# A change to a kernel

A Trainium2 kernel in Tile. Each change is traced through the code before it is run; then its result is given, and at the end why.

## The inputs

From the reference program:

~~~python
kernel_name = 'mk_gnn_resnorm_d1_gnn_r8_6c7342'
_drawn_inputs = setup_inputs
def setup_inputs(seed: int=0):
    np.random.seed(seed)
    _w = jnp.asarray
    def _rec_inputs():
        import jax
        import jax.numpy as jnp
        _gk = jax.random.key(seed)
        x = -0.0005121 + 1.001 * jax.random.normal(jax.random.fold_in(_gk, 1), (12500, 64), jnp.float32)
        _s = jax.random.randint(jax.random.fold_in(_gk, 2), (100000,), 0, 12500, jnp.int32)
        _d = jax.random.randint(jax.random.fold_in(_gk, 3), (100000,), 0, 12500, jnp.int32)
        _loop = jnp.arange(12500, dtype=jnp.int32)
        src = jnp.concatenate([_s, _d, _loop])
        dst = jnp.concatenate([_d, _s, _loop])
        _o = jnp.argsort(dst, stable=True)
        src = src[_o]
        dst = dst[_o]
        edge_attr_32 = 0.000216709 + 1.00012 * jax.random.normal(jax.random.fold_in(_gk, 12), (212500, 32), jnp.float32)
        return (x, src, dst, edge_attr_32)
    x, src, dst, edge_attr_32 = _rec_inputs()
    def _L0_gnn_setup():
        import jax, jax.numpy as jnp
        import numpy as np
        N_NODES = 6250
        N_EDGES = 100000
        D_NODE = 64
        D_EDGE = 32
        D_HID = 128
        def _mlp(x, W1, b1, W2, b2):
            return jax.nn.relu(x @ W1 + b1) @ W2 + b2
        key = jax.random.key(seed)
        ks = jax.random.split(key, 12)
        inp = {'nodes': jax.random.normal(ks[0], (N_NODES, D_NODE), dtype=jnp.float32), 'row': jax.random.randint(ks[1], (N_EDGES,), 0, N_NODES, dtype=jnp.int32), 'col': jax.random.randint(ks[2], (N_EDGES,), 0, N_NODES, dtype=jnp.int32), 'edge_features': jax.random.normal(ks[3], (N_EDGES, D_EDGE), dtype=jnp.float32)}
        d_in_msg = 2 * D_NODE + D_EDGE
        inp['mW1'] = jax.random.normal(ks[4], (d_in_msg, D_HID), dtype=jnp.float32) / np.sqrt(d_in_msg)
        inp['mb1'] = jnp.zeros((D_HID,), dtype=jnp.float32)
        inp['mW2'] = jax.random.normal(ks[5], (D_HID, D_NODE), dtype=jnp.float32) / np.sqrt(D_HID)
        inp['mb2'] = jnp.zeros((D_NODE,), dtype=jnp.float32)
        d_in_upd = 2 * D_NODE
        inp['uW1'] = jax.random.normal(ks[6], (d_in_upd, D_HID), dtype=jnp.float32) / np.sqrt(d_in_upd)
        inp['ub1'] = jnp.zeros((D_HID,), dtype=jnp.float32)
        inp['uW2'] = jax.random.normal(ks[7], (D_HID, D_NODE), dtype=jnp.float32) / np.sqrt(D_HID)
        inp['ub2'] = jnp.zeros((D_NODE,), dtype=jnp.float32)
        return inp
    _L0_gnn_all = _L0_gnn_setup()
    _L0_gnn_in = {k: v for k, v in _L0_gnn_all.items() if k in ('mW1', 'mb1', 'mW2', 'mb2', 'uW1', 'ub1', 'uW2', 'ub2')}
    del _L0_gnn_all
    return {'x': x, 'src': src, 'dst': dst, 'edge_attr_32': edge_attr_32, 'L0_gnn_mW1': _L0_gnn_in['mW1'], 'L0_gnn_mb1': _L0_gnn_in['mb1'], 'L0_gnn_mW2': _L0_gnn_in['mW2'], 'L0_gnn_mb2': _L0_gnn_in['mb2'], 'L0_gnn_uW1': _L0_gnn_in['uW1'], 'L0_gnn_ub1': _L0_gnn_in['ub1'], 'L0_gnn_uW2': _L0_gnn_in['uW2'], 'L0_gnn_ub2': _L0_gnn_in['ub2']}
def setup_inputs(seed=0):
    import zlib
    import numpy as np
    out = dict(_drawn_inputs(seed))
    spreads = {'L0_gnn_mb1': (0.0, 0.1),
     'L0_gnn_mb2': (0.0, 0.1),
     'L0_gnn_ub1': (0.0, 0.437),
     'L0_gnn_ub2': (0.0, 0.358)}
    factors = {}
    for name, (base, spread) in spreads.items():
        noise = np.random.default_rng([zlib.crc32(name.encode()), seed]).standard_normal(out[name].shape)
        drawn = base * np.exp(spread * noise) if base else spread * noise
        out[name] = jnp.asarray(drawn.astype(out[name].dtype))
    for name, factor in factors.items():
        out[name] = (out[name] * factor).astype(out[name].dtype)
    return out
~~~

## The kernel

This version passes the check below.

~~~python
from contextlib import ExitStack
import numpy as np
import concourse.bass as bass
import concourse.tile as tile
from concourse import mybir
from concourse.masks import make_identity
from concourse._compat import with_exitstack
F32 = mybir.dt.float32
BF16 = mybir.dt.bfloat16
I32 = mybir.dt.int32
U8 = mybir.dt.uint8
AF = mybir.ActivationFunctionType
ALU = mybir.AluOpType
ET = mybir.EngineType
PSUM = bass.MemoryType.PSUM
DRAM = bass.MemoryType.DRAM
P = 128
N = 12500
E = 212500
D = 64
DE = 32
H = 128
EPS = 1e-5
W = 32
TG = 3
GE = TG * P
G = (E + GE - 1) // GE
SB = 4
AHEAD = 16
RING = AHEAD + 4
BLOCKS = 3
NW = 2 * SB
NH = 3
NT = (E + P - 1) // P
NP = N + 44
CH = 512
NEAR_NODES = 1024
BITS = 16
NEAR_GROUPS = 24
SHORT = 10
TIMES = 4
EVERY = 4
BEGIN = 18
VCOLS = 64
def tiles_of(g):
    n = min(GE, E - g * GE)
    return [min(P, n - j * P) for j in range((n + P - 1) // P)]
def plan():
    import math
    def least(g):
        q = min(1.0, g * GE / E)
        return g * GE * N / E - 6.0 * math.sqrt((E - N) * q * (1 - q)) * N / E - 6
    chunks, b = [], 0
    for e in [c * CH for c in range(1, N // CH + 1)] + [N]:
        n = e - b
        chunks.append((b, *((P, n // P) if n % P == 0 else (n // 2, 2)),
                       next((g for g in range(G) if least(g) >= e), G)))
        b = e
    return chunks
PLAN = plan()
class Own:
    def __init__(self, nc, ctx):
        def on(name, *shape, of=nc.sbuf_tensor):
            return ctx.enter_context(of(name, list(shape), F32)).ap()
        self.s = [on(f"own_s{i}", P, TG, D + W) for i in range(RING)]
        self.st = [on(f"own_st{i}", P, SB * GE) for i in range(BLOCKS)]
        self.wm = [on(f"own_wm{i}", P, H) for i in range(NW)]
        self.h = [on(f"own_h{i}", P, TG, H) for i in range(NH)]
        self.ident = on("own_ident", P, P)
        self.one = on("own_one", P, 1)
        self.at = (nc.sbuf_base + 31) // 32 * 32
        self.xc = on("own_xc", P, NP)
        self.ps = [[on(f"own_ps{i}{k}", P, 512, of=nc.psum_tensor) for k in range(3)]
                   for i in range(2)]
@with_exitstack
def ordered(ctx: ExitStack, tc: tile.TileContext, a, own, ok):
    nc = tc.nc
    x, out = a["x"], a["out"]
    const = ctx.enter_context(tc.tile_pool(name="const", bufs=1))
    xwp = ctx.enter_context(tc.tile_pool(name="xw", bufs=2))
    iop = ctx.enter_context(tc.tile_pool(name="iota_ps", bufs=1, space=PSUM))
    ups = ctx.enter_context(tc.tile_pool(name="upd_ps", bufs=1, space=PSUM))
    early = ctx.enter_context(ExitStack())
    temp = early.enter_context(tc.tile_pool(name="temp", bufs=1))
    ident, wm = own.ident, own.wm
    xc = own.xc[: D + 2]
    xc_bytes = own.xc.bitcast(U8)
    src_sb = const.tile([P, NT], I32, name="src_sb")
    first = AHEAD * TG
    nc.sync.dma_start(src_sb[:, :first], a["src"][:, :first])
    loads, places_by, copy_by, relu_by, sums_by, wm_by, turn_by = ({} for _ in range(7))
    efs_by, hidden_by = {}, {}
    columned = {g: i for i, g in enumerate(range(BEGIN + EVERY, G - SHORT, EVERY))}
    def after(first, *others):
        tc.declare_no_dep(first.ins, group="quiet", reason="waits for the last of a step")
        for i in others:
            tc.add_manual_dep(
                first.ins, i.ins.name,
                mybir.DependencyInfo(mybir.DependencyClass.Sync, mybir.DependencyReason.DATA),
                reason="the kernel's own rings",
            )
        return first
    def gather(g):
        s = own.s[g % RING]
        loads[g] = [
            nc.gpsimd.indirect_dma_start(
                out=s[:p, j, :D], out_offset=None, in_=x[:, :],
                in_offset=bass.IndirectOffsetOnAxis(
                    ap=src_sb[:p, g * TG + j : g * TG + j + 1], axis=0),
            )
            for j, p in enumerate(tiles_of(g)) if j or g not in columned
        ]
        for i in loads[g]:
            after(i, *([turn_by[g - RING]] if g >= RING else []))
    iota_i = const.tile([P, W], F32, name="iota_i")
    nc.gpsimd.iota(iota_i, pattern=[[1, W]], base=0, channel_multiplier=0,
                   allow_small_or_imprecise_dtypes=True)
    ident_t = const.tile([P, P], F32, name="ident_t")
    make_identity(nc, ident_t)
    for g in range(AHEAD):
        gather(g)
    ones = const.tile([P, P], F32, name="ones")
    nc.vector.memset(ones, 1.0)
    eps = const.tile([P, 1], F32, name="eps")
    nc.vector.memset(eps, EPS)
    zero = const.tile([P, NP // P], F32, name="zero")
    nc.vector.memset(zero, 0.0)
    nc.vector.tensor_copy(ident, ident_t)
    nc.vector.memset(own.one, 1.0)
    iota = iop.tile([P, W], F32, name="iota")
    nc.vector.tensor_copy(iota, iota_i)
    nc.vector.memset(xc[:, N:], 0.0)
    first_i = temp.tile([P, G], I32, name="first_i")
    nc.sync.dma_start(first_i, a["firsts"].to_broadcast([P, G]))
    dlc_i = temp.tile([P, G * TG], I32, name="dlc_i")
    nc.sync.dma_start(dlc_i, a["dst_cols"])
    nc.sync.dma_start(xc[D : D + 1, :].rearrange("o (p n) -> o p n", p=P), zero)
    nc.sync.dma_start(xc[D + 1 :, :].rearrange("o (p n) -> o p n", p=P), ones[:, : NP // P])
    w1b = const.tile([D + 2, H], F32, name="w1b")
    nc.vector.memset(w1b[D : D + 1, :], 0.0)
    nc.scalar.dma_start(w1b[:D, :], a["mW1"][D : 2 * D, :])
    nc.scalar.dma_start(w1b[D + 1 :, :], a["mb1"][None, :])
    nc.scalar.dma_start(xc[:D, :NEAR_NODES], a["xT"][:, :NEAR_NODES])
    wm_loads = [
        [nc.sync.dma_start(t[:D, :], a["mW1"][:D, :]),
         nc.sync.dma_start(t[D + W :, :], a["mW1"][2 * D :, :])] for t in wm
    ]
    def bit(k):
        nodes = [NEAR_NODES + (N - NEAR_NODES) * i // BITS for i in (k, k + 1)]
        tiles = [first + (NT - first) * i // BITS for i in (k, k + 1)]
        nc.sync.dma_start(src_sb[:, slice(*tiles)], a["src"][:, slice(*tiles)])
        nc.sync.dma_start(xc[:D, slice(*nodes)], a["xT"][:, slice(*nodes)])
    halves = [(0, G // 2), (G // 2, G)]
    firsts_f = [own.ps[0][k][:, : g1 - g0] for k, (g0, g1) in enumerate(halves)]
    for f, (g0, g1) in zip(firsts_f, halves):
        nc.vector.tensor_copy(f, first_i[:, g0:g1])
    high = temp.tile([1, G], F32, name="high")
    nc.vector.memset(high, float(N - 1))
    nc.vector.memset(high[:, :NEAR_GROUPS], float(NEAR_NODES - W))
    start_f = temp.tile([1, G], F32, name="start_f")
    for f, (g0, g1) in zip(firsts_f, halves):
        nc.vector.tensor_scalar(start_f[:, g0:g1], f[0:1, :], 0.0, None, ALU.max)
    nc.vector.tensor_tensor(start_f, start_f, high, ALU.min)
    start_i = const.tile([1, G], I32, name="start_i")
    nc.vector.tensor_copy(start_i, start_f)
    dlc = const.tile([P, G * TG], F32, name="dlc")
    nc.vector.tensor_copy(dlc, dlc_i)
    for f, (g0, g1) in zip(firsts_f, halves):
        part = dlc[:, g0 * TG : g1 * TG].rearrange("p (g j) -> p g j", j=TG)
        nc.vector.tensor_tensor(
            part, part, f.unsqueeze(2).to_broadcast([P, g1 - g0, TG]), ALU.subtract)
    w2t = const.tile([D, H], F32, name="w2t")
    nc.scalar.dma_start(w2t, a["mW2T"])
    b2 = const.tile([D, 1], F32, name="b2")
    nc.scalar.dma_start(b2, a["mb2"][:, None])
    u1s = const.tile([D, H], F32, name="u1s")
    nc.scalar.dma_start(u1s, a["uW1"][D:, :])
    ux = const.tile([D + 1, H], F32, name="ux")
    nc.scalar.dma_start(ux[:D, :], a["uW1"][:D, :])
    ub1 = const.tile([H, 1], F32, name="ub1")
    nc.scalar.dma_start(ub1, a["ub1"][:, None])
    u2 = const.tile([H, D], F32, name="u2")
    nc.scalar.dma_start(u2, a["uW2"])
    u2b = const.tile([P, D], F32, name="u2b")
    nc.scalar.dma_start(u2b, a["ub2"][None, :].to_broadcast([P, D]))
    wps = ups.tile([H, CH], F32, name="u_ps").rearrange("p (n h) -> p n h", n=4)
    nc.tensor.matmul(wps[:, 0], w2t, u1s, start=True, stop=True)
    nc.tensor.matmul(wps[0:1, 1], b2, u1s, start=True, stop=True)
    wc = const.tile([H, H], F32, name="wc")
    nc.vector.tensor_copy(wc, wps[:, 0])
    nc.vector.tensor_copy(ux[D : D + 1, :], wps[0:1, 1])
    off = temp.tile([P, G * TG], F32, name="off")
    valid = temp.tile([P, 2], F32, name="valid")
    nc.vector.tensor_scalar(off, dlc, 0.0, 0.0, ALU.is_ge, ALU.add, accum_out=valid[:, 0:1])
    nc.vector.tensor_scalar(off, dlc, W - 1.0, 0.0, ALU.is_le, ALU.add, accum_out=valid[:, 1:2])
    low = temp.tile([1, G], F32, name="low")
    opens = [0, *(closes for *_, closes in PLAN)]
    for (base, *_), g0, g1 in zip([*PLAN, (N,)], opens, [*opens[1:], G]):
        if g0 < g1:
            nc.vector.memset(low[:, g0:g1], float(base))
    wrong = temp.tile([1, 2, G], F32, name="wrong")
    nwrong = temp.tile([1, 1], F32, name="nwrong")
    for f, (g0, g1) in zip(firsts_f, halves):
        nc.vector.tensor_tensor(wrong[:, 0, g0:g1], f[0:1, :], low[:, g0:g1], ALU.is_lt)
        nc.vector.tensor_tensor(wrong[:, 1, g0:g1], f[0:1, :], high[:, g0:g1], ALU.is_gt)
    nc.vector.tensor_reduce(nwrong, wrong, mybir.AxisListType.XY, ALU.add)
    vps = ups.tile([H, CH], F32, name="u_ps")
    for i in range(2):
        nc.tensor.matmul(vps[0:1, 0:1], ones[:, 0:1], valid[:, i : i + 1], start=i == 0,
                         stop=i == 1)
    nv = temp.tile([1, 1], F32, name="nv")
    nc.vector.tensor_tensor(nv, vps[0:1, 0:1], nwrong, ALU.subtract)
    nc.vector.tensor_scalar(ok, nv, float(E + P * G * TG), None, ALU.is_equal)
    agg = const.tile([P, NP], F32, name="agg")
    nc.vector.memset(agg, 0.0)
    early.close()
    up = ctx.enter_context(tc.tile_pool(name="upd", bufs=2))
    ixp = ctx.enter_context(tc.tile_pool(name="index", bufs=3))
    starts, xws, indices, columns_by = {}, {}, {}, {}
    def inputs(b):
        if b * SB >= G:
            return
        c0, c1 = b * SB * GE, min(E, (b + 1) * SB * GE)
        efs_by[b] = nc.sync.dma_start(own.st[b % BLOCKS][D + W :, : c1 - c0], a["efT"][:, c0:c1])
        after(efs_by[b], *([hidden_by[(b - BLOCKS + 1) * SB - 1]] if b >= BLOCKS else []))
    def columns(g):
        t, c = own.st[g // SB % BLOCKS], (g % SB) * GE
        return t, c, sum(tiles_of(g))
    def places(b):
        g, n = b * SB, min(SB, G - b * SB)
        if n <= 0:
            return
        _, v = nc.values_load_multi_w_load_instructions(
            start_i[0:1, g : g + n], engines=[ET.DVE], min_val=0, max_val=N - 1,
            skip_runtime_bounds_check_because="they were clamped to the nodes on the chip",
        )
        xw = xwp.tile([D + 2, SB, W], F32, name="xw")
        for i in range(n):
            starts[g + i] = v[i]
            nc.vector.tensor_copy(xw[:, i, :], xc[:, bass.ds(v[i], W)])
        xws[b] = xw, n
    def windows(b, wp, own_bank=True):
        xw, n = xws.pop(b)
        did = nc.tensor.matmul(wp[: n * W, :], xw[:, :n, :], w1b, start=True, stop=True)
        def copies():
            for i in range(n):
                g = b * SB + i
                c = nc.vector.tensor_copy(wm[g % NW][D : D + W, :], wp[i * W : (i + 1) * W, :])
                after(c, *([did] if own_bank else []), *([hidden_by[g - NW]] if g >= NW else []))
                wm_by[g] = c
        return did, copies
    def onehot(g):
        if g >= G:
            return
        places_by[g] = nc.vector.tensor_tensor(
            own.s[g % RING][:, :, D:], iota.unsqueeze(1).to_broadcast([P, TG, W]),
            dlc[:, g * TG : (g + 1) * TG].unsqueeze(2).to_broadcast([P, TG, W]), ALU.is_equal,
        )
        after(places_by[g], *([sums_by[g - RING]] if g >= RING else []))
    def turn(g, ps):
        s = own.s[g % RING]
        xt = ps[0][: D + W, :GE]
        did = [
            nc.tensor.transpose(xt[:, j * P : j * P + p], s[:p, j, :], ident[:p, :p])
            for j, p in enumerate(tiles_of(g))
        ]
        def copy(step):
            t, c, n = columns(g)
            turn_by[g] = step
            whole = [(slice(D + W), slice(n))]
            apart = [(slice(D, D + W), slice(P)), (slice(D + W), slice(P, n))]
            copies = [
                after(nc.scalar.activation(t[r, c : c + n][:, m], xt[r, m], AF.Copy), step)
                for r, m in (apart if g in columned else whole)
            ]
            if g >= BLOCKS * SB:
                after(copies[0], hidden_by[g - BLOCKS * SB])
            copy_by[g] = copies
            return copies
        return did, [*loads.pop(g), places_by[g]], copy
    def hidden(g, ps):
        t, c, n = columns(g)
        sizes = tiles_of(g)
        pre = ps[1][:, : TG * H].rearrange("p (j h) -> p j h", h=H)
        did = [
            nc.tensor.matmul(pre[:p, j, :], t[:, c + j * P : c + j * P + p], wm[g % NW],
                             start=True, stop=True)
            for j, p in enumerate(sizes)
        ]
        needs = [*copy_by[g], *columns_by.get(g, {}).values(), wm_by[g], efs_by[g // SB],
                 *(wm_loads[g] if g < NW else ())]
        def relu(step):
            hidden_by[g] = step
            h = own.h[g % NH]
            if len(set(sizes)) == 1:
                relu_by[g] = [nc.scalar.activation(h, pre, AF.Relu)]
            else:
                relu_by[g] = [nc.scalar.activation(h[:p, j, :], pre[:p, j, :], AF.Relu)
                              for j, p in enumerate(sizes)]
            for i in relu_by[g]:
                after(i, step, *([sums_by[g - NH]] if g >= NH else []))
            return relu_by[g]
        return did, needs, relu
    def sums(g, ps):
        h, s = own.h[g % NH], own.s[g % RING]
        sizes = tiles_of(g)
        sg = ps[2][:, : TIMES * W].rearrange("p (t w) -> p t w", w=W)
        counted = ps[2][0:1, TIMES * W :][:, :W]
        did = []
        for j, p in enumerate(sizes):
            did.append(nc.tensor.matmul(
                sg, h[:p, j, :],
                s[:p, j, D:].unsqueeze(1).to_broadcast([p, TIMES, W]),
                start=j == 0, stop=j == len(sizes) - 1))
        for j, p in enumerate(sizes):
            did.append(nc.tensor.matmul(counted, own.one[:p], s[:p, j, D:],
                                        start=j == 0, stop=j == len(sizes) - 1))
        def add(step):
            sums_by[g] = step
            at = bass.ds(starts.pop(g), W)
            return [
                after(nc.vector.tensor_tensor(agg[:, at], sg[:, 0, :], agg[:, at], ALU.add), step),
                after(nc.vector.tensor_tensor(xc[D : D + 1, at], counted,
                                              xc[D : D + 1, at], ALU.add), step),
            ]
        return did, [*relu_by[g], *copy_by[g]], add
    def update(base, p, n):
        rows, q = slice(base, base + p * n), p * n
        def load():
            xin = up.tile([P, 4, D], F32, name="xin")
            nc.sync.dma_start(xin[:p, :n], x[rows, :].rearrange("(p n) d -> p n d", p=p))
            return xin
        def first(xin):
            u_ps = ups.tile([H, CH], F32, name="u_ps")
            nc.tensor.matmul(u_ps[:, :q], wc, agg[:, rows], start=True, stop=False)
            nc.tensor.matmul(u_ps[:, :q], ux, xc[: D + 1, rows], start=False, stop=True)
            u = up.tile([H, CH], F32, name="u")
            nc.scalar.activation(u[:, :q], u_ps[:, :q], AF.Relu, bias=ub1)
            nc.vector.tensor_tensor(xin[:p, :n], xin[:p, :n],
                                    u2b[:p].unsqueeze(1).to_broadcast([p, n, D]), ALU.add)
            return xin, u
        def second(xu):
            xin, u = xu
            o_ps = ups.tile([H, CH], F32, name="u_ps")[:, : 4 * D].rearrange(
                "p (n d) -> p n d", n=4)
            for k in range(n):
                nc.tensor.matmul(o_ps[:p, k], u[:, k:q:n], u2, start=True, stop=True)
            y = up.tile([P, 4, D], F32, name="y")
            nc.vector.tensor_tensor(y[:p, :n], o_ps[:p, :n], xin[:p, :n], ALU.add)
            stats = up.tile([P, 4, nc.vector.BN_STATS_DIM], F32, name="stats")
            mv = up.tile([P, 4, nc.vector.BN_AGGR_DIM], F32, name="mv")
            for k in range(n):
                nc.vector.bn_stats(stats[:p, k], y[:p, k])
                nc.vector.bn_aggr(mv[:p, k], stats[:p, k])
            rstd = up.tile([P, 4], F32, name="rstd")
            nc.scalar.activation(rstd[:p, :n], mv[:p, :n, 1], AF.Sqrt, bias=eps[:p])
            return y, mv, rstd
        def third(ymr):
            y, mv, rstd = ymr
            nc.vector.reciprocal(rstd[:p, :n], rstd[:p, :n])
            o = up.tile([P, 4, D], F32, name="o")
            for k in range(n):
                nc.vector.tensor_scalar(
                    o[:p, k], y[:p, k], mv[:p, k, 0:1], rstd[:p, k : k + 1],
                    ALU.subtract, ALU.mult,
                )
            nc.sync.dma_start(out[rows, :].rearrange("(p n) d -> p n d", p=p), o[:p, :n])
        return [load, first, second, third]
    def indexes(i):
        if i < len(columned):
            t = (BEGIN + (i + 1) * EVERY) * TG
            raw = ixp.tile([1, P], I32, name="raw")
            nc.sync.dma_start(raw, a["src_rows"][t : t + 1, :])
            indices[i] = raw, ixp.tile([1, P], I32, name="index")
    def addresses(i):
        if i < len(columned):
            raw, index = indices[i]
            nc.vector.tensor_scalar(index, raw, 4.0, float(own.at), ALU.mult, ALU.add)
    def fetch(k):
        i, n = divmod(k - BEGIN, EVERY)
        if not 0 <= i < len(columned):
            return
        if n == 0:
            indexes(i + 1)
        if n == EVERY - 1:
            addresses(i + 1)
        g = BEGIN + (i + 1) * EVERY
        t, first_c, _ = columns(g)
        to, by = t.bitcast(U8), columns_by.setdefault(g, {})
        for engine, b, e in ((ET.DVE, 0, VCOLS), (ET.Activation, VCOLS, P)):
            c0, c1 = (b + (e - b) // EVERY * m for m in (n, n + 1))
            _, v = nc.values_load_multi_w_load_instructions(
                indices[i][1][0:1, c0:c1], engines=[engine],
                min_val=own.at, max_val=own.at + 4 * (N - 1),
                skip_runtime_bounds_check_because="a source is one of the nodes",
            )
            for c, at in zip(range(c0, c1), v):
                o = to[:D, 4 * (first_c + c) : 4 * (first_c + c + 1)]
                x_at = xc_bytes[:D, bass.ds(at - own.at, 4)]
                if engine == ET.DVE:
                    by[engine] = nc.vector.tensor_copy(o, x_at)
                else:
                    by[engine] = nc.scalar.activation(o, x_at, AF.Copy)
                after(by[engine], *([hidden_by[g - BLOCKS * SB]] if n == 0 and c == b else []))
    waiting = [(closes, update(base, p, n)) for base, p, n, closes in PLAN]
    now = []
    def step_update(g):
        nonlocal now
        if not now and waiting and waiting[0][0] <= g:
            steps = waiting.pop(0)[1]
            now = [steps[0](), *steps[1:]]
        elif now:
            got = now[1](now[0])
            now = [got, *now[2:]] if len(now) > 2 else []
    users = {part: [[], []] for part in (turn, hidden, sums)}
    def step(*work):
        parts, used = [], []
        for part, g in work:
            ps, old = own.ps[g % 2], users[part][g % 2]
            parts.append((part, g, *part(g, ps)))
            used += old
        did = [i for p in parts for i in p[2]]
        after(did[0], *used, *(i for p in parts for i in p[3]))
        copies = None
        for part, g, *_ in parts:
            if part is sums:
                for b in [b for b in xws if (b - 1) * SB <= g][:1]:
                    last, copies = windows(b, own.ps[g % 2][2][:, (TIMES + 1) * W :][:, :H])
                    did.append(last)
        for i in did[:-1]:
            tc.no_tile_sem_insts.add(i.ins.name)
            tc.add_to_no_dep_group("quiet", i.ins)
        for part, g, _, _, follow in parts:
            if part is sums:
                step_update(g)
            users[part][g % 2] = follow(did[-1])
            if part is sums and copies:
                copies()
                users[part][g % 2] += [wm_by[b * SB + i] for i in range(min(SB, G - b * SB))]
    inputs(0)
    inputs(1)
    places(0)
    windows(0, ups.tile([H, CH], F32, name="u_ps")[:, :H], False)[1]()
    onehot(0)
    onehot(1)
    indexes(0)
    addresses(0)
    made = summed = 0
    for k in range(G):
        if k < BITS:
            bit(k)
        if k % SB == 2:
            inputs(k // SB + 2)
        if k % SB == 1:
            places(k // SB + 1)
        if k < G - SHORT:
            step((turn, k), *([(hidden, k - 2)] if k > 1 else []),
                 *([(sums, k - 4)] if k > 3 else []))
            made, summed = max(0, k - 1), max(0, k - 3)
        else:
            step((turn, k))
            for _ in range(2):
                if summed < made:
                    step((sums, summed))
                    summed += 1
            for _ in range(2):
                if made <= k:
                    step((hidden, made))
                    made += 1
        onehot(k + 2)
        fetch(k)
        if k + AHEAD < G:
            gather(k + AHEAD)
    while summed < G:
        step((sums, summed))
        summed += 1
    while now or waiting:
        step_update(G)
R = 4
FULL = E // (P * R)
TAIL = E - FULL * R * P
LOAD = 4
NEAR = 3
ROWS = (N + P + P - 1) // P * P
SUMS = H + 1
CHUNKS = [(c * P * R, P, R) for c in range(N // (P * R))]
REST = N - len(CHUNKS) * P * R
CHUNKS.append((N - REST, REST // 2, 2))
assert REST % 2 == 0 and REST // 2 <= P and 0 < TAIL < P
@with_exitstack
def unordered(ctx: ExitStack, tc: tile.TileContext, a, own):
    nc = tc.nc
    x, out, src, dst = a["x"], a["out"], a["src"], a["dst_cols"]
    mW1, mb1, uW1 = a["mW1"], a["mb1"], a["uW1"]
    const = ctx.enter_context(tc.tile_pool(name="zconst", bufs=1))
    dram = ctx.enter_context(tc.tile_pool(name="zdram", bufs=1, space=DRAM))
    NF = FULL * R
    src_sb = const.tile([P, NF + 1], I32, name="zsrc_sb")
    nc.sync.dma_start(src_sb, src)
    dst_sb = const.tile([P, NF + 1], I32, name="zdst_sb")
    nc.scalar.dma_start(dst_sb, dst[:, : NF + 1])
    w1ab = const.tile([D + 1, 2, H], F32, name="w1ab")
    nc.sync.dma_start(w1ab[:D], mW1[0 : 2 * D, :].rearrange("(s k) h -> k s h", s=2))
    nc.vector.memset(w1ab[D : D + 1, 0, :], 0.0)
    nc.sync.dma_start(w1ab[D : D + 1, 1, :], mb1[None, :])
    w1c = const.tile([DE, H], F32, name="w1c")
    nc.sync.dma_start(w1c, mW1[2 * D :, :])
    w2 = const.tile([H, D], F32, name="w2")
    nc.sync.dma_start(w2, a["mW2"])
    b2 = const.tile([1, D], F32, name="zb2")
    nc.sync.dma_start(b2, a["mb2"][None, :])
    u1 = const.tile([D, 2, H], F32, name="u1")
    nc.sync.dma_start(u1, uW1.rearrange("(s k) h -> k s h", s=2))
    u1b = const.tile([H, 1], F32, name="u1b")
    nc.sync.dma_start(u1b, a["ub1"][:, None])
    u2 = const.tile([H, D], F32, name="zu2")
    nc.sync.dma_start(u2, a["uW2"])
    u2b = const.tile([1, D], F32, name="zu2b")
    nc.sync.dma_start(u2b, a["ub2"][None, :])
    xT_sb = own.xc[: D + 1, :N]
    nc.vector.memset(xT_sb[D : D + 1, :], 1.0)
    nc.scalar.dma_start(xT_sb[:D, :], a["xT"])
    ident = const.tile([P, P], F32, name="zident")
    make_identity(nc, ident)
    ones = const.tile([P, P], F32, name="zones")
    nc.vector.memset(ones, 1.0)
    eps = const.tile([P, 1], F32, name="zeps")
    nc.vector.memset(eps, EPS)
    before = const.tile([P, P], F32, name="before")
    nc.gpsimd.affine_select(
        before, ones, pattern=[[-1, P]], base=0, channel_multiplier=1,
        compare_op=ALU.is_gt, fill=0.0,
    )
    spare = const.tile([P, 1], F32, name="spare")
    nc.gpsimd.iota(spare, pattern=[[0, 1]], base=N, channel_multiplier=1,
                   allow_small_or_imprecise_dtypes=True)
    dst_f = const.tile([P, NF + 1], F32, name="zdst_f")
    away = const.tile([P, NF + 1], F32, name="away")
    nc.vector.tensor_copy(dst_f, dst_sb)
    nc.vector.tensor_scalar(away, dst_f, -1.0, spare, ALU.mult, ALU.add)
    tables = [dram.tile([ROWS, SUMS], F32, name=f"sums{r}") for r in range(R)]
    per = ROWS // P
    part = per // 3
    assert part * 3 == per
    with tc.tile_pool(name="zero", bufs=1) as zp:
        zero = zp.tile([P, part * SUMS], F32, name="zzero")
        nc.vector.memset(zero, 0.0)
        for t in tables:
            flat = t.rearrange("(p a) w -> p (a w)", p=P)
            for k in range(3):
                nc.sync.dma_start(flat[:, k * part * SUMS : (k + 1) * part * SUMS], zero)
    by_src = dram.tile([N, H], F32, name="by_src")
    by_dst = dram.tile([N, H], F32, name="zby_dst")
    with tc.tile_pool(name="nodes", bufs=3) as np_, tc.tile_pool(
        name="znodes_ps", bufs=1, space=PSUM
    ) as nps:
        for base, p, n in CHUNKS:
            s = np_.tile([P, R, H], F32, name="za")
            d = np_.tile([P, R, H], F32, name="zb")
            ps = nps.tile([P, R, 2, H], F32, name="zps")
            for k in range(n):
                nc.tensor.matmul(
                    ps[:p, k].rearrange("p s h -> p (s h)"), xT_sb[:, base + k : base + p * n : n],
                    w1ab.rearrange("k s h -> k (s h)"), start=True, stop=True,
                )
            nc.vector.tensor_copy(s[:p, :n], ps[:p, :n, 0, :])
            nc.scalar.activation(d[:p, :n], ps[:p, :n, 1, :], AF.Copy)
            rows = slice(base, base + p * n)
            nc.sync.dma_start(by_src[rows, :].rearrange("(p n) h -> p n h", p=p), s[:p, :n])
            nc.scalar.dma_start(by_dst[rows, :].rearrange("(p n) h -> p n h", p=p), d[:p, :n])
    with tc.tile_pool(name="zef", bufs=3) as efp, tc.tile_pool(
        name="zgather", bufs=NEAR + 2
    ) as gp, tc.tile_pool(name="zedge", bufs=3) as ep, tc.tile_pool(
        name="zedge_ps", bufs=2, space=PSUM
    ) as eps_:
        ef_tiles = {}
        gathered = {}
        span = LOAD * R * P
        def load(b):
            c0, c1 = b * span, min(E, (b + 1) * span)
            if c0 < c1:
                t = efp.tile([DE, span], F32, name="ef_t")
                nc.sync.dma_start(t[:, : c1 - c0], a["efT"][:, c0:c1])
                ef_tiles[b] = t
        def tiles(g):
            return (R, P) if g < FULL else (1, TAIL)
        def gather(g):
            m, p = tiles(g)
            s = gp.tile([P, R, H], F32, name="zs")
            d = gp.tile([P, R, H], F32, name="zd")
            for j in range(m):
                t = g * R + j
                for o, table, idx in ((s, by_src, src_sb), (d, by_dst, dst_sb)):
                    nc.gpsimd.indirect_dma_start(
                        out=o[:p, j, :], out_offset=None, in_=table[:, :],
                        in_offset=bass.IndirectOffsetOnAxis(ap=idx[:p, t : t + 1], axis=0),
                    )
            gathered[g] = s, d
        def edges(g):
            m, p = tiles(g)
            t0 = g * R
            row = eps_.tile([P, R, P], F32, name="row", tag="zps")
            same = ep.tile([P, R, P], F32, name="same")
            sums = ep.tile([P, R, SUMS], F32, name="sums")
            earlier = ep.tile([P, R], F32, name="earlier")
            unused = ep.tile([P, P], F32, name="unused")
            rows_to = ep.tile([P, R], I32, name="rows_to")
            go = ep.tile([P, R], F32, name="go")
            for j in range(m):
                nc.tensor.transpose(
                    row[:p, j, :p], dst_f[:p, t0 + j : t0 + j + 1].to_broadcast([p, p]),
                    ident[:p, :p],
                )
            for j in range(m):
                col = dst_f[:p, t0 + j : t0 + j + 1]
                nc.vector.scalar_tensor_tensor(
                    same[:p, j, :p], row[:p, j, :p], col, ones[:p, :p],
                    op0=ALU.is_equal, op1=ALU.mult, accum_out=sums[:p, j, H:SUMS],
                )
                nc.vector.scalar_tensor_tensor(
                    unused[:p, :p], row[:p, j, :p], col, before[:p, :p],
                    op0=ALU.is_equal, op1=ALU.mult, accum_out=earlier[:p, j : j + 1],
                )
            nc.vector.scalar_tensor_tensor(
                go[:p, :m], earlier[:p, :m], 0.0, away[:p, t0 : t0 + m],
                op0=ALU.is_gt, op1=ALU.mult,
            )
            nc.vector.tensor_tensor(rows_to[:p, :m], go[:p, :m], dst_f[:p, t0 : t0 + m], ALU.add)
            hp = eps_.tile([P, R, H], F32, name="hp", tag="zps")
            t = ef_tiles[g // LOAD]
            for j in range(m):
                c = (g % LOAD) * R * P + j * P
                nc.tensor.matmul(hp[:p, j, :], t[:, c : c + p], w1c, start=True, stop=True)
            s, d = gathered.pop(g)
            pre = ep.tile([P, R, H], F32, name="zpre")
            nc.vector.tensor_tensor(pre[:p, :m], hp[:p, :m], s[:p, :m], ALU.add)
            nc.vector.tensor_tensor(pre[:p, :m], pre[:p, :m], d[:p, :m], ALU.add)
            h = ep.tile([P, R, H], F32, name="zh")
            nc.scalar.activation(h[:p, :m], pre[:p, :m], AF.Relu)
            sp = eps_.tile([P, R, H], F32, name="sp", tag="zps")
            for j in range(m):
                nc.tensor.matmul(sp[:p, j, :], same[:p, j, :p], h[:p, j, :], start=True, stop=True)
            nc.scalar.activation(sums[:p, :m, :H], sp[:p, :m], AF.Copy)
            for j in range(m):
                nc.gpsimd.indirect_dma_start(
                    out=tables[j][:, :],
                    out_offset=bass.IndirectOffsetOnAxis(ap=rows_to[:p, j : j + 1], axis=0),
                    in_=sums[:p, j, :], in_offset=None, compute_op=ALU.add,
                )
        load(0)
        load(1)
        for g in range(NEAR):
            gather(g)
        for g in range(FULL + 1):
            if g % LOAD == 0:
                load(g // LOAD + 2)
            if g + NEAR <= FULL:
                gather(g + NEAR)
            edges(g)
    with tc.tile_pool(name="zupd", bufs=2) as up, tc.tile_pool(
        name="zupd_in", bufs=2
    ) as ip, tc.tile_pool(name="zupd_ps", bufs=2, space=PSUM) as ups:
        for base, p, n in CHUNKS:
            rows = slice(base, base + p * n)
            q = p * n
            tab = ip.tile([P, R, R, SUMS], F32, name="tab")
            for r in range(R):
                eng = nc.sync if r % 2 else nc.scalar
                eng.dma_start(
                    tab[:p, r, :n], tables[r][rows, :].rearrange("(p n) w -> p n w", p=p)
                )
            xin = ip.tile([P, R, D], F32, name="zxin")
            nc.sync.dma_start(xin[:p, :n], x[rows, :].rearrange("(p n) d -> p n d", p=p))
            nc.vector.tensor_tensor(tab[:p, 0, :n], tab[:p, 0, :n], tab[:p, 1, :n], ALU.add)
            nc.vector.tensor_tensor(tab[:p, 2, :n], tab[:p, 2, :n], tab[:p, 3, :n], ALU.add)
            nc.vector.tensor_tensor(tab[:p, 0, :n], tab[:p, 0, :n], tab[:p, 2, :n], ALU.add)
            hT_ps = ups.tile([H, P * R], F32, name="hT_ps", tag="zps")
            cT_ps = ups.tile([1, P * R], F32, name="cT_ps", tag="zps")
            for k in range(n):
                nc.tensor.transpose(hT_ps[:, k * p : (k + 1) * p], tab[:p, 0, k, :H], ident[:p, :p])
                nc.tensor.transpose(cT_ps[:, k * p : (k + 1) * p], tab[:p, 0, k, H:SUMS],
                                    ident[:p, :p])
            hT = up.tile([H, P * R], F32, name="hT")
            nc.scalar.activation(hT[:, :q], hT_ps[:, :q], AF.Copy)
            cT = up.tile([1, P * R], F32, name="cT")
            nc.vector.tensor_copy(cT[:, :q], cT_ps[:, :q])
            ag_ps = ups.tile([D, P * R], F32, name="ag_ps", tag="zps")
            nc.tensor.matmul(ag_ps[:, :q], w2, hT[:, :q], start=True, stop=False)
            nc.tensor.matmul(ag_ps[:, :q], b2, cT[:, :q], start=False, stop=True)
            ag = up.tile([D, P * R], F32, name="ag")
            nc.vector.tensor_copy(ag[:, :q], ag_ps[:, :q])
            xk = up.tile([D, P * R], F32, name="xk")
            for k in range(n):
                nc.vector.tensor_copy(xk[:, k * p : (k + 1) * p],
                                      xT_sb[:D, base + k : base + q : n])
            u_ps = ups.tile([H, P * R], F32, name="zu_ps", tag="zps")
            nc.tensor.matmul(u_ps[:, :q], u1[:, 0, :], xk[:, :q], start=True, stop=False)
            nc.tensor.matmul(u_ps[:, :q], u1[:, 1, :], ag[:, :q], start=False, stop=True)
            u = up.tile([H, P * R], F32, name="zu")
            nc.scalar.activation(u[:, :q], u_ps[:, :q], AF.Relu, bias=u1b)
            o_ps = ups.tile([P, R, D], F32, name="o_ps", tag="zps")
            for k in range(n):
                nc.tensor.matmul(o_ps[:p, k], u[:, k * p : (k + 1) * p], u2,
                                 start=True, stop=False)
                nc.tensor.matmul(o_ps[:p, k], ones[:1, :p], u2b, start=False, stop=True)
            y = up.tile([P, R, D], F32, name="zy")
            nc.vector.tensor_tensor(y[:p, :n], o_ps[:p, :n], xin[:p, :n], ALU.add)
            stats = up.tile([P, R, nc.vector.BN_STATS_DIM], F32, name="zstats")
            mv = up.tile([P, R, nc.vector.BN_AGGR_DIM], F32, name="zmv")
            for k in range(n):
                nc.vector.bn_stats(stats[:p, k], y[:p, k])
                nc.vector.bn_aggr(mv[:p, k], stats[:p, k])
            rstd = up.tile([P, R], F32, name="zrstd")
            nc.scalar.activation(rstd[:p, :n], mv[:p, :n, 1], AF.Sqrt, bias=eps[:p])
            nc.vector.reciprocal(rstd[:p, :n], rstd[:p, :n])
            o = up.tile([P, R, D], F32, name="zo")
            for k in range(n):
                nc.vector.tensor_scalar(
                    o[:p, k], y[:p, k], mv[:p, k, 0:1], rstd[:p, k : k + 1],
                    ALU.subtract, ALU.mult,
                )
            nc.sync.dma_start(out[rows, :].rearrange("(p n) d -> p n d", p=p), o[:p, :n])
@with_exitstack
def gnn_layer(ctx: ExitStack, nc, a):
    own = Own(nc, ctx)
    tc = ctx.enter_context(tile.TileContext(nc))
    flag = ctx.enter_context(tc.tile_pool(name="flag", bufs=1))
    ok = flag.tile([1, 1], I32, name="ok")
    with tc.manual_schedule():
        ordered(tc, a, own, ok)
    good = nc.values_load(ok[0:1, 0:1], min_val=0, max_val=1,
                          skip_runtime_bounds_check_because="a comparison's result")
    with tc.If(good == 0):
        with tc.manual_schedule():
            unordered(tc, a, own)
def kernel(**inputs):
    import concourse.bacc as bacc
    from concourse.bass_utils import run_bass_kernel_spmd
    v = {k.removeprefix("L0_gnn_"): np.asarray(a) for k, a in inputs.items()}
    x, ef = v["x"], v["edge_attr_32"]
    def padded(d, n, fill):
        return np.concatenate([d, np.full(n - len(d), fill, d.dtype)])
    arrays = {
        "x": x,
        "xT": x.T,
        "src": padded(v["src"], NT * P, 0).reshape(NT, P).T,
        "src_rows": padded(v["src"], NT * P, 0).reshape(NT, P),
        "dst_cols": padded(v["dst"], G * TG * P, -1).reshape(G * TG, P).T,
        "firsts": v["dst"][::GE].reshape(1, G),
        "efT": ef.T,
        "mW2T": v["mW2"].T,
    }
    for k in ("mW1", "mb1", "mW2", "mb2", "uW1", "ub1", "uW2", "ub2"):
        arrays[k] = v[k]
    nc = bacc.Bacc("TRN2", target_bir_lowering=False, num_devices=1)
    given, args = {}, {}
    for k, a in arrays.items():
        given[f"in_{k}"] = a = np.ascontiguousarray(a)
        args[k] = nc.dram_tensor(f"in_{k}", a.shape, mybir.dt.from_np(a.dtype),
                                 kind="ExternalInput").ap()
    args["out"] = nc.dram_tensor("out", (N, D), F32, kind="ExternalOutput").ap()
    gnn_layer(nc, args)
    r = run_bass_kernel_spmd(nc, [given], core_ids=[0])
    return r.results[0]["out"]
~~~

## The check

Each version is built for the chip and then run in the instruction-level simulator with its race detector on. The run must end, and the outputs must be finite and agree with the reference within bounds. A version can fail by a data race, a semaphore race, a deadlock, NaN or inf, wrong values, a read of memory that it has not written, or a refusal by the build. The simulator fills memory that was never written with NaN and refuses most reads of bytes that still belong to an earlier tile. Tile gives a tile its slot at its first write; tiles of one tag take their slots in the order in which the code first writes them, while other ready work may be reordered; a deadlock over slots is found when the kernel is built. The race detector takes semaphore waits and drains, with what follows from them, as order. Queue order serves between TensorE's matmuls and transposes, except in the row-tile case below; on another engine it does not order a compute instruction's write after an earlier compute instruction's read, whatever the distance. It also counts as data races, when nothing orders them, two engines on one PSUM bank and 32-partition quadrant, reads included; two matmuls from different row tiles of one tiling mode into one bank and quadrant; and two Pool instructions in which different Q7 cores both read or both write the same 16 partitions, the cores being counted from each operand's start partition. A wait on an engine's compute instruction covers its earlier compute instructions. Most reads of SBUF or PSUM bytes last written under another tensor's name are refused, padding included.

## Change 1, to the kernel above

~~~diff
--- before.py
+++ after.py
@@ -39,9 +39,11 @@
 NEAR_GROUPS = 24
 SHORT = 10
 TIMES = 4
-EVERY = 4
 BEGIN = 18
-VCOLS = 64
+VCOLS = (8, 12)
+ACOLS = (12, 8)
+COLS = sum(VCOLS + ACOLS)
+SPAN = 8
 def tiles_of(g):
     n = min(GE, E - g * GE)
     return [min(P, n - j * P) for j in range((n + P - 1) // P)]
@@ -58,6 +60,9 @@
         b = e
     return chunks
 PLAN = plan()
+COPIED = []
+while BEGIN - (-P * (len(COPIED) + 1) // COLS) < G - SHORT:
+    COPIED.append(BEGIN - (-P * (len(COPIED) + 1) // COLS))
 class Own:
     def __init__(self, nc, ctx):
         def on(name, *shape, of=nc.sbuf_tensor):
@@ -90,7 +95,7 @@
     nc.sync.dma_start(src_sb[:, :first], a["src"][:, :first])
     loads, places_by, copy_by, relu_by, sums_by, wm_by, turn_by = ({} for _ in range(7))
     efs_by, hidden_by = {}, {}
-    columned = {g: i for i, g in enumerate(range(BEGIN + EVERY, G - SHORT, EVERY))}
+    columned = set(COPIED)
     def after(first, *others):
         tc.declare_no_dep(first.ins, group="quiet", reason="waits for the last of a step")
         for i in others:
@@ -215,7 +220,7 @@
     nc.vector.memset(agg, 0.0)
     early.close()
     up = ctx.enter_context(tc.tile_pool(name="upd", bufs=2))
-    ixp = ctx.enter_context(tc.tile_pool(name="index", bufs=3))
+    ixp = ctx.enter_context(tc.tile_pool(name="index", bufs=2))
     starts, xws, indices, columns_by = {}, {}, {}, {}
     def inputs(b):
         if b * SB >= G:
@@ -367,41 +372,46 @@
             nc.sync.dma_start(out[rows, :].rearrange("(p n) d -> p n d", p=p), o[:p, :n])
         return [load, first, second, third]
     def indexes(i):
-        if i < len(columned):
-            t = (BEGIN + (i + 1) * EVERY) * TG
-            raw = ixp.tile([1, P], I32, name="raw")
-            nc.sync.dma_start(raw, a["src_rows"][t : t + 1, :])
-            indices[i] = raw, ixp.tile([1, P], I32, name="index")
+        n = min(SPAN * COLS, P * len(COPIED) - i * SPAN * COLS)
+        if n > 0:
+            indices[i] = ixp.tile([1, SPAN * COLS], I32, name="index")
+            nc.sync.dma_start(indices[i][:, :n], a["src_copied"][:, i * SPAN * COLS :][:, :n])
     def addresses(i):
-        if i < len(columned):
-            raw, index = indices[i]
-            nc.vector.tensor_scalar(index, raw, 4.0, float(own.at), ALU.mult, ALU.add)
+        if i in indices:
+            t = indices[i]
+            nc.vector.tensor_scalar(t, t, 4.0, float(own.at), ALU.mult, ALU.add)
     def fetch(k):
-        i, n = divmod(k - BEGIN, EVERY)
-        if not 0 <= i < len(columned):
+        i, n = divmod(k - BEGIN, SPAN)
+        if i < 0:
             return
         if n == 0:
             indexes(i + 1)
-        if n == EVERY - 1:
+        if n == SPAN - 2:
             addresses(i + 1)
-        g = BEGIN + (i + 1) * EVERY
-        t, first_c, _ = columns(g)
-        to, by = t.bitcast(U8), columns_by.setdefault(g, {})
-        for engine, b, e in ((ET.DVE, 0, VCOLS), (ET.Activation, VCOLS, P)):
-            c0, c1 = (b + (e - b) // EVERY * m for m in (n, n + 1))
+        c0 = (k - BEGIN) * COLS
+        for engine, count in [*((ET.DVE, c) for c in VCOLS), *((ET.Activation, c) for c in ACOLS)]:
+            count = min(count, P * len(COPIED) - c0)
+            if count <= 0:
+                return
+            b = c0 - i * SPAN * COLS
             _, v = nc.values_load_multi_w_load_instructions(
-                indices[i][1][0:1, c0:c1], engines=[engine],
+                indices[i][0:1, b : b + count], engines=[engine],
                 min_val=own.at, max_val=own.at + 4 * (N - 1),
                 skip_runtime_bounds_check_because="a source is one of the nodes",
             )
-            for c, at in zip(range(c0, c1), v):
-                o = to[:D, 4 * (first_c + c) : 4 * (first_c + c + 1)]
+            for q, at in zip(range(c0, c0 + count), v):
+                g, c = COPIED[q // P], q % P
+                t, first_c, _ = columns(g)
+                o = t.bitcast(U8)[:D, 4 * (first_c + c) : 4 * (first_c + c + 1)]
                 x_at = xc_bytes[:D, bass.ds(at - own.at, 4)]
+                by = columns_by.setdefault(g, {})
+                new = engine not in by
                 if engine == ET.DVE:
                     by[engine] = nc.vector.tensor_copy(o, x_at)
                 else:
                     by[engine] = nc.scalar.activation(o, x_at, AF.Copy)
-                after(by[engine], *([hidden_by[g - BLOCKS * SB]] if n == 0 and c == b else []))
+                after(by[engine], *([hidden_by[g - BLOCKS * SB]] if new else []))
+            c0 += count
     waiting = [(closes, update(base, p, n)) for base, p, n, closes in PLAN]
     now = []
     def step_update(g):
@@ -744,7 +754,7 @@
         "x": x,
         "xT": x.T,
         "src": padded(v["src"], NT * P, 0).reshape(NT, P).T,
-        "src_rows": padded(v["src"], NT * P, 0).reshape(NT, P),
+        "src_copied": np.concatenate([v["src"][g * GE :][:P] for g in COPIED])[None],
         "dst_cols": padded(v["dst"], G * TG * P, -1).reshape(G * TG, P).T,
         "firsts": v["dst"][::GE].reshape(1, G),
         "efT": ef.T,
~~~

### Trace

1. Hunks in order.
- Constants: `EVERY` goes; `VCOLS = (8, 12)`, `ACOLS = (12, 8)`, `COLS` = 40, `SPAN` = 8.
- `COPIED`: new list of groups whose first tile comes by column copy.
- `columned = set(COPIED)`: steers `gather` and the `apart` copies in `turn`.
- `ixp` goes from 3 to 2 bufs.
- `indexes`: one I32 tile `[1, 320]`, tag `index`, loaded from `src_copied`; `raw` goes.
- `addresses`: now in place on the whole tile `t`, at `n == SPAN - 2`.
- `fetch`: 40 columns per trip in four register loads, written into `own.st`.
- Host: `src_copied` replaces `src_rows`.

2. `COPIED`. G = ceil(212500/384) = 554, so `G - SHORT` = 544. Entry m is 18 + ceil(128(m+1)/40) = 18 + ceil(3.2(m+1)): 22, 25, 28, 31, 34, 38, and so on. The bound needs ceil(3.2(m+1)) ≤ 525. For m+1 = 164, 524.8 rounds to 525, group 543. For m+1 = 165, 528 gives 546, which is out. `len(COPIED)` = 164, and the total is 128·164 = 20992 columns. Group 543 starts at edge 208512 and has 128 edges in range, so `src_copied` has shape (1, 20992).

3. Are a group's columns traced before its consumer? Column q is fetched at trip k = 18 + q // 40. Entry 0 (group 22) has columns 0..127, trips 18..21. Entry 4 (group 34) has 512..639, trips 30..33. Entry 163 (group 543) has 20864..20991, trips 539..542. The last trip is always g − 1. `hidden(g)` is traced at trip g + 2, or in the tail for the last groups, so `columns_by.get(g, {}).values()` holds the last copy of each engine by then. A wait on an engine's compute instruction covers its earlier compute instructions, which orders all the copies before the matmul.

4. Reuse of `own.st`. The first copy per engine and group waits on `hidden_by[g - BLOCKS * SB]` = `hidden_by[g - 12]`, through `new = engine not in by`. The earliest fetch for g is at trip g − 4, and `hidden(g - 12)` was traced at trip g − 10, so the key exists. Group g − 12 has the same block `g // SB % BLOCKS` and the same column `(g % SB) * GE`, so it is the previous reader of those bytes. Later copies on that engine follow the waiting one in a strict FIFO queue. The write-after-read hazard is closed by that `after`. The `apart` copy leaves rows `:D` of columns `:P` untouched, so it does not overlap the column copies.

5. Source rows in `xc`. `bit(k)` loads `xc[:D]` at trips 0..15, and the first fetch is at trip 18. `COPIED[0]` = 22 ≥ `AHEAD` = 16, so the early gathers are whole. For a copied group, rows `s[:, 0, :D]` keep the data of an earlier group under the same name `own_s`. Group 22 uses slot 22 % 20 = 2, gathered whole for group 2; group 25 uses slot 5; group 38 uses slot 18, gathered whole for group 18. Every slot's first group (0..19) is outside `COPIED`, so the transpose reads written bytes.

6. Index ranges. `b = c0 - i * SPAN * COLS` runs from 0 at n = 0 to 280 + 32 = 312 at n = 7, with count 8, ending at 320, inside the tile. At trip 542: i, n = divmod(524, 8) = 65, 4; c0 = 20960; b = 160. The counts are 8, 12, 12, reaching 20992, then 0 returns. The last read ends at b = 192. Each load takes at most 12 values, fewer than the 16 the old code loaded. The arithmetic 4·12499 + `own.at` stays far below 2^24, so the fp32 ALU is exact.

7. Slots of tag `index`, bufs 2. Tile i + 1 is first written at trip 18 + 8i and takes the slot of tile i − 1, whose last read was at trip 17 + 8i, traced earlier. Tile 0 and tile 1 take fresh slots. The DMA on the sync queue waits only for instructions traced before it, so no cycle forms. Space: the old pool held 2 tags × 3 × 512 B = 3072 B; the new one holds 2 × 1280 B = 2560 B. The pool shrinks.

8. In-place `addresses`. `tensor_scalar(t, t, 4.0, float(own.at), ...)` has identical input and output patterns, so each element is read before it is written. It runs once per tile: tile 0 before the loop, tile i + 1 at n = 6 of span i. No tile is scaled twice. Tile orders it after the DMA and before the register loads, as these are pool-tile accesses.

9. Who writes the bytes that `addresses` reads? The DMA writes `indices[i][:, :n]` with `n = min(SPAN * COLS, P * len(COPIED) - i * SPAN * COLS)`. For i = 0..64, n = 320: 20992 − 64·320 = 512 ≥ 320. For i = 65, n = 20992 − 20800 = 192. For i = 66, n = −128, so no tile is made and `addresses(66)` does nothing.
Tile 65 is made by `indexes(65)` at i = 64, n = 0, trip 530. Its DMA covers elements 0..191. `addresses(65)` is called at i = 64, n = 6, trip 536, below G. It takes `t = indices[i]` whole, not `t[:, :n]`, and reads elements 0..319. Does any line write elements 192..319 of tile 65 before that read? There is no memset, and the only earlier writer is the 192-element DMA. The slot was last held by tile 63 (odd tiles alternate in one slot of two), so bytes 768..1279 of the row still hold tile 63's addresses. The check states that the simulator refuses most reads of bytes that still belong to an earlier tile. The old code never met this, since `raw` was always loaded whole at `[1, P]`.

10. Would the values matter? The fetches of tile 65 stop at b = 192, so the stale tail never becomes an address and the output would not be altered. The fault is the read itself: 128 elements that tile 65 has not written.

11. The fallback `unordered` reads `src` and `dst_cols` only and is untouched by the diff; `src_rows` has no remaining reader.

12. Weighing. Steps 3 to 8 close the ordering of the copies, the ring reuse, the index bounds, the slot rotation and the space. Step 9 gives a fault that is certain on every schedule: at trip 536, the vector instruction in `addresses(65)` reads elements 192..319 of a tile written only up to 191, with an earlier tile's data in them. No earlier fault was found in trips 18..535. The forecast is a refused read of memory that still holds another tile's data, late in the main loop.

Verdict before the run: it reads memory that it has not written, or goes out of bounds (chance of passing: 7 in 100).

### Result

The version read memory that it had not written, or went out of bounds.

~~~text
RuntimeError: Attempt to read data for sbuf tensor index_80948 (id: 431) accessed memory that's potentially conflicting with
  - index_78445 (line 377, id: 419)
~~~

## Trying a fix

Step 9 found this fault. `index_80948` is tile 65, loaded only in elements 0 to 191 but scaled whole by `addresses(65)`; `index_78445` is tile 63, the slot's earlier holder. A repair must limit the scaling to the loaded `n` elements; keeping the tile's slice in `indices` does so for every user.

~~~diff
--- before.py
+++ after.py
@@ -375,5 +375,5 @@
         n = min(SPAN * COLS, P * len(COPIED) - i * SPAN * COLS)
         if n > 0:
-            indices[i] = ixp.tile([1, SPAN * COLS], I32, name="index")
+            indices[i] = ixp.tile([1, SPAN * COLS], I32, name="index")[:, :n]
             nc.sync.dma_start(indices[i][:, :n], a["src_copied"][:, i * SPAN * COLS :][:, :n])
     def addresses(i):
~~~

For tile 65 the in-place scaling now covers 192 elements, exactly those the DMA wrote, and the register loads end at 192. Tiles 0 to 64 keep all 320. Tile and slot sizes stay the same. Trips 543 onward return before any index read, and no tile 66 exists. The remaining risk is a fault after trip 536 that the refusal hid, such as a race in the handover to the tail; steps 3 and 4 cover that order. Chance of passing: 88 in 100.

The patched version passed the check.

The pass confirms that reading only the written part of the last `index` tile removes the refusal; the patched version was not run on a chip. It cures the fault: the scaling no longer reads the 128 unwritten elements. Nothing of the change is given up, and no other place needs mending. The message gives no i, but `n` is below 320 for tile 65 alone, so the patch alters nothing else and the pass bears out that tile 65 was the reader. The try's "must limit the scaling" is too strict: writing elements 192 to 319 before the scaling, for example from a padded host array, would also remove the read of unwritten bytes.

## Why change 1 failed

The deciding rule comes from the check: most reads of bytes that still belong to an earlier tile are refused, and this one was, whether or not the values are used later. In the kernel before the change, `addresses` read `raw`, which its DMA filled whole at `[1, P]`.

The code settles the chip question: `fetch` reads the last tile only up to element 191, so the stale tail never becomes an address, and only the checker objects (not run on a chip).

The trace in hindsight. Step 9 decided it, and its numbers recount correctly: 20992, 192, trips 530 and 536, and bytes 768..1279.

Step 11 is false in "reads `src` and `dst_cols` only": `unordered` also reads `x`, `xT`, `efT` and the weights. It does not read `src_rows`, so the conclusion stands.

Step 9's "last held by tile 63" inferred the slot rotation from `bufs=2`; the message confirms an earlier `index` tile but not its number. The order in step 8 holds: Tile orders accesses to a pool tile from the reads and writes it records. The patched version keeps the in-place write, `bufs=2` and `fetch`, and it passed. The trace named no second fault, and none showed.

To carry over. When a change batches loads into fixed-size pool tiles and the last load is cut to `[:, :n]`, compute n for the last batch and check that every later instruction that reads that tile, in-place ones included, stays within those n elements, or that the rest of the tile is written first.
